# Keeping bf16 copies of the FFN and output-projection weights in DRAM for reuse, with DMA transposes for the first tiles of the last layer and merged store semaphores

A Trainium2 kernel in raw Bass for eight cores, reviewed for correctness before it was run.

## The reference

~~~python
import numpy as np
import jax
import jax.numpy as jnp
def _softmax(x, axis=-1):
    return jax.nn.softmax(x, axis=axis)
def _gelu(x):
    return jax.nn.gelu(x, approximate=True)
def _silu(x):
    return jax.nn.silu(x)
def _sigmoid(x):
    return jax.nn.sigmoid(x)
def _layernorm(x, axis=-1, eps=1e-5):
    m = jnp.mean(x, axis=axis, keepdims=True)
    v = jnp.var(x, axis=axis, keepdims=True)
    return (x - m) / jnp.sqrt(v + eps)
def _scatter_add(tgt, idx, src, axis=0):
    return tgt.at[idx].add(src)
def _segment_sum(src, seg, n):
    return jax.ops.segment_sum(src, seg, n)
kernel_name = 'mk_macaron_d1_jaxref_2048_daf3ff'
def setup_inputs(seed: int = 0):
    np.random.seed(seed)
    _w = jnp.asarray
    def _L0_attn_setup():
        import jax, jax.numpy as jnp
        import numpy as np
        HIDDEN = 2048
        NUM_HEADS = 16
        HEAD_DIM = 128
        BLOCK_SIZE = 64
        NUM_ACTIVE_BLOCKS = 4
        NEG_INF = -1e+30
        def _block_diagonal_additive_mask(seq_len: int) -> jnp.ndarray:
            bandwidth = NUM_ACTIVE_BLOCKS // 2
            bid = jnp.arange(seq_len) // BLOCK_SIZE
            active = jnp.abs(bid[:, None] - bid[None, :]) <= bandwidth
            return jnp.where(active, 0.0, NEG_INF).astype(jnp.float32)
        key = jax.random.key(seed)
        k0, k1, k2, k3, k4 = jax.random.split(key, 5)
        B, S = (2, 2048)
        scale = 1.0 / np.sqrt(HIDDEN)
        return {'hidden_states': jax.random.normal(k0, (B, S, HIDDEN), dtype=jnp.float32), 'Wq': jax.random.normal(k1, (HIDDEN, NUM_HEADS * HEAD_DIM), dtype=jnp.float32) * scale, 'Wk': jax.random.normal(k2, (HIDDEN, NUM_HEADS * HEAD_DIM), dtype=jnp.float32) * scale, 'Wv': jax.random.normal(k3, (HIDDEN, NUM_HEADS * HEAD_DIM), dtype=jnp.float32) * scale, 'Wo': jax.random.normal(k4, (NUM_HEADS * HEAD_DIM, HIDDEN), dtype=jnp.float32) * scale}
    _L0_attn_in = _L0_attn_setup()
    def _L0_ffn_setup():
        import jax, jax.numpy as jnp
        import numpy as np
        B, S, D, K, R = (4, 2048, 2048, 8, 64)
        key = jax.random.key(seed)
        ks = jax.random.split(key, 7)
        x = jax.random.normal(ks[0], (B, S, D), dtype=jnp.float32)
        U = jax.random.normal(ks[1], (K, D, R), dtype=jnp.float32) * 0.02
        V = jax.random.normal(ks[2], (K, R, D), dtype=jnp.float32) * 0.02
        W1 = jax.random.normal(ks[3], (D, D), dtype=jnp.float32) * 0.02
        b1 = jnp.zeros((D,), dtype=jnp.float32)
        W2 = jax.random.normal(ks[4], (D, K), dtype=jnp.float32) * 0.02
        b2 = jnp.zeros((K,), dtype=jnp.float32)
        return {'x': x, 'U': U, 'V': V, 'W1': W1, 'b1': b1, 'W2': W2, 'b2': b2}
    _L0_ffn_in = _L0_ffn_setup()
    _d = {
        "L0_attn_hidden_states": _L0_attn_in["hidden_states"],
        "L0_attn_Wq": _L0_attn_in["Wq"],
        "L0_attn_Wk": _L0_attn_in["Wk"],
        "L0_attn_Wv": _L0_attn_in["Wv"],
        "L0_attn_Wo": _L0_attn_in["Wo"],
        "L0_ffn_U": _L0_ffn_in["U"],
        "L0_ffn_V": _L0_ffn_in["V"],
        "L0_ffn_W1": _L0_ffn_in["W1"],
        "L0_ffn_b1": _L0_ffn_in["b1"],
        "L0_ffn_W2": _L0_ffn_in["W2"],
        "L0_ffn_b2": _L0_ffn_in["b2"],
    }
    _x0 = _d["L0_attn_hidden_states"]
    _d["L0_attn_hidden_states"] = jax.random.normal(jax.random.fold_in(jax.random.key(seed), 1), (4, 4096, 2048), dtype=_x0.dtype)
    del _x0
    return _d
def reference(L0_attn_hidden_states, L0_attn_Wq, L0_attn_Wk, L0_attn_Wv, L0_attn_Wo, L0_ffn_U, L0_ffn_V, L0_ffn_W1, L0_ffn_b1, L0_ffn_W2, L0_ffn_b2):
    def _L0_attn_ref(hidden_states, Wq, Wk, Wv, Wo):
        import jax, jax.numpy as jnp
        import numpy as np
        HIDDEN = 2048
        NUM_HEADS = 16
        HEAD_DIM = 128
        BLOCK_SIZE = 64
        NUM_ACTIVE_BLOCKS = 4
        NEG_INF = -1e+30
        def _block_diagonal_additive_mask(seq_len: int) -> jnp.ndarray:
            bandwidth = NUM_ACTIVE_BLOCKS // 2
            bid = jnp.arange(seq_len) // BLOCK_SIZE
            active = jnp.abs(bid[:, None] - bid[None, :]) <= bandwidth
            return jnp.where(active, 0.0, NEG_INF).astype(jnp.float32)
        B, S, _ = hidden_states.shape
        scaling = HEAD_DIM ** (-0.5)
        def split_heads(x):
            return x.reshape(B, S, NUM_HEADS, HEAD_DIM).transpose(0, 2, 1, 3)
        q = split_heads(hidden_states @ Wq)
        k = split_heads(hidden_states @ Wk)
        v = split_heads(hidden_states @ Wv)
        mask = _block_diagonal_additive_mask(S)
        scores = jnp.einsum('bhsd,bhtd->bhst', q, k) * scaling + mask[None, None]
        attn = jax.nn.softmax(scores.astype(jnp.float32), axis=-1).astype(q.dtype)
        out = jnp.einsum('bhst,bhtd->bhsd', attn, v)
        out = out.transpose(0, 2, 1, 3).reshape(B, S, NUM_HEADS * HEAD_DIM)
        return out @ Wo
    def _L0_ffn_ref(x, U, V, W1, b1, W2, b2):
        import jax, jax.numpy as jnp
        import numpy as np
        B, S, D, K, R = (4, 2048, 2048, 8, 64)
        h = jax.nn.relu(jnp.einsum('bsd,de->bse', x, W1) + b1)
        alpha = jax.nn.softmax(jnp.einsum('bse,ek->bsk', h, W2) + b2, axis=-1)
        vx = jnp.einsum('krd,bsd->bskr', V, x)
        uvx = jnp.einsum('kdr,bskr->bskd', U, vx)
        out = jnp.einsum('bsk,bskd->bsd', alpha, uvx)
        return out
    x = L0_attn_hidden_states
    x = x + 0.5 * _L0_ffn_ref(_layernorm(x, axis=-1), L0_ffn_U, L0_ffn_V, L0_ffn_W1, L0_ffn_b1, L0_ffn_W2, L0_ffn_b2)
    x = x + _L0_attn_ref(_layernorm(x, axis=-1), L0_attn_Wq, L0_attn_Wk, L0_attn_Wv, L0_attn_Wo)
    x = x + 0.5 * _L0_ffn_ref(_layernorm(x, axis=-1), L0_ffn_U, L0_ffn_V, L0_ffn_W1, L0_ffn_b1, L0_ffn_W2, L0_ffn_b2)
    return x
~~~

## The kernel before

This version passed the check below.

Parts that the change does not touch are left out, as marked.

~~~python
from collections import deque
from contextlib import ExitStack
import numpy as np
import ml_dtypes
import concourse.bass as bass
import concourse.mybir as mybir
from concourse.bass_utils import run_bass_kernel_spmd
F32 = mybir.dt.float32
BF16 = mybir.dt.bfloat16
AF = mybir.ActivationFunctionType
ALU = mybir.AluOpType
AX = mybir.AxisListType
BF = ml_dtypes.bfloat16
D = 2048
NT = 17
NQ = 16
NEG = -1.0e30
EPS = 1e-5
QSCALE = float(128 ** -0.5)
BLOCKS = [[(0, 1), (1, 2), (3, 2)], [(5, 2), (7, 1)], [(8, 3)], [(11, 3)], [(14, 3)]]
GROUPS = [(0, 3), (3, 2), (5, 3), (8, 3), (11, 3), (14, 3)]
QGROUPS = [(0, 3), (3, 2), (5, 3), (8, 3), (11, 3), (14, 2)]
NG = 6
GROUP_OF = {t: g for g, (a, n) in enumerate(GROUPS) for t in range(a, a + n)}
PAIRS = 8
ENGS = ("sync", "scalar", "vector", "tensor", "gpsimd")
# ... lines 27 to 31 left out
class Prog:
# ... lines 33 to 39 left out
    def stage(self, name):
        for eng, short in (("vector", "dve"), ("scalar", "act"), ("tensor", "pe"),
                           ("gpsimd", "pool")):
            self.done[eng] = self.new_sem(f"{short}_{name}")
    def wait(self, eng, *tokens):
        for tok in tokens:
            if tok is None:
                continue
# ... lines 48 to 50 left out
            self.waited[eng][id(sem)] = v
            self.queue[eng].append(("wait", sem, v))
    def op(self, eng, fn, *tokens):
        self.wait(eng, self.before.get(eng), *tokens)
        sem = self.done[eng]
        sem.n += 1
# ... lines 57 to 59 left out
    def mm(self, fn, last=False):
# ... lines 61 to 66 left out
        return (sem, sem.n)
    def dma(self, eng, sem, dst, src, *tokens):
        self.wait(eng, *tokens)
        sem.n += 16
        self.queue[eng].append(("op", lambda e: e.dma_start(dst, src), sem, 16))
        return (sem, sem.n)
    def dma_turn(self, sem, dst, src, *tokens):
        self.wait("sync", *tokens)
        sem.n += 16
        self.queue["sync"].append(("op", lambda e: e.dma_start_transpose(dst, src), sem, 16))
        return (sem, sem.n)
    def flush(self):
        with self.nc.Block() as blk:
            def body(lst):
                def run(e):
                    for kind, a, sem, v in lst:
                        if kind == "wait":
                            e.wait_ge(a.h, sem)
                        else:
                            ins = a(e)
                            if sem is not None:
                                ins.then_inc(sem.h, v)
                return run
            lists = {e: [(k, a, b, (c[0] if c else None)) for k, a, b, *c in self.queue[e]]
                     for e in ENGS}
            blk.sync(body(lists["sync"]))
            blk.scalar(body(lists["scalar"]))
            blk.vector(body(lists["vector"]))
            blk.tensor(body(lists["tensor"]))
            blk.gpsimd(body(lists["gpsimd"]))
class Pool:
    def __init__(self, buffers):
        self.free = deque((b, ()) for b in buffers)
    def take(self):
        return self.free.popleft()
    def give(self, b, *tokens):
        self.free.append((b, tokens))
class Banks:
    def __init__(self, handles):
# ... lines 106 to 112 left out
def build_nc():
    nc = bass.Bass("TRN2", target_bir_lowering=False)
    dx = nc.dram_tensor("x", [NT * 128, D], F32, kind="ExternalInput")
    dw1 = nc.dram_tensor("w1", [D, D], F32, kind="ExternalInput")
    dwq = nc.dram_tensor("wq", [PAIRS * 128, 4096], F32, kind="ExternalInput")
    dwk = nc.dram_tensor("wk", [PAIRS * 128, 4096], F32, kind="ExternalInput")
    dwv = nc.dram_tensor("wv", [PAIRS * 128, 4096], F32, kind="ExternalInput")
    dwo = nc.dram_tensor("wo", [4 * 128, 8192], F32, kind="ExternalInput")
    dvf = nc.dram_tensor("vflat", [128, 8192], F32, kind="ExternalInput")
    duf = nc.dram_tensor("uflat", [128, 8192], F32, kind="ExternalInput")
    dw2 = nc.dram_tensor("w2p", [128, 128], F32, kind="ExternalInput")
    db1 = nc.dram_tensor("b1t", [128, 16], F32, kind="ExternalInput")
    db2 = nc.dram_tensor("b2b", [128, 8], F32, kind="ExternalInput")
    didb = nc.dram_tensor("d_idb", [128, 128], BF16, kind="ExternalInput")
    dy = nc.dram_tensor("y", [NQ * 128, D], F32, kind="ExternalOutput")
    x1d = nc.dram_tensor("x1d", [NQ * 128, D], F32, kind="Internal")
    x2d = nc.dram_tensor("x2d", [NQ * 128, D], F32, kind="Internal")
    xn2d = nc.dram_tensor("xn2d", [NT * 128, D], BF16, kind="Internal")
    od = nc.dram_tensor("od", [NQ * 128, D], BF16, kind="Internal")
    ctx = ExitStack()
    base = (nc.sbuf_base + 31) // 32 * 32
    def at(name, off, cols, dt):
        return nc.alloc_sbuf_tensor_at(name, [128, cols], dt, offset=base + off)
    def psum(name, cols):
        return ctx.enter_context(nc.psum_tensor(name, [128, cols], F32))
    sems = {}
    def S(name):
        if name not in sems:
            sems[name] = Sem(ctx.enter_context(nc.semaphore(name)))
        return sems[name]
    p = Prog(nc, S)
    def view(t, off, *dims):
        if isinstance(t, bass.AP):
            off += t.offset
            t = t.tensor
        return bass.AP(t, off, [[t.ap().ap[0][0], 128], *[list(d) for d in dims]])
    W1a = [at(f"W1a{e}", 4096 * e, D, BF16) for e in range(16)]
    Va = at("Va", 65536, 8192, BF16)
    Ua = at("Ua", 81920, 8192, BF16)
    Xa = [at(f"Xa{s}", 98304 + 8192 * s, D, F32) for s in range(7)]
    xnTa = at("xnTa", 155648, 6 * D, BF16)
# ... lines 154 to 173 left out
    xslots = [139264, 49152, 57344, 98304, 106496, 114688, 65536, 90112]
    Xc = [at(f"Xc{i}", o, D, F32) for i, o in enumerate(xslots)]
    W1c = [at(f"W1c{s}", o, 8192, BF16) for s, o in enumerate((73728, 122880, 0, 16384))]
    Vc = at("Vc", 147456, 8192, BF16)
    Uc = at("Uc", 32768, 8192, BF16)
    xnTc = at("xnTc", 173056, 6 * D, BF16)
    xnc = [at(f"xnc{s}", 197632 + 4096 * s, D, BF16) for s in range(2)]
    hTc = [at(f"hTc{s}", 205824 + 768 * s, 384, BF16) for s in range(3)]
# ... lines 182 to 184 left out
    def tiny(name, cols, dt):
        size = cols * (4 if dt == F32 else 2)
        t = at(name, small[0], cols, dt)
        small[0] += (size + 31) // 32 * 32
# ... lines 189 to 200 left out
    R = [psum(f"R{i}", 512) for i in range(4)]
# ... lines 202 to 206 left out
    Sb = [pS, pX]
    def rows(dram, r):
        return dram[r * 128:(r + 1) * 128, :]
    p.stage("first")
    cst = {}
    for name, dst, src in (("idb", idb, didb), ("b1t", b1T, db1), ("b2b", B2b, db2)):
        cst[name] = p.dma("scalar", S("c_" + name), dst[:, :], src[:, :])
    cst["mhalf"] = p.op("vector", lambda e: e.memset(mhalf[:, :], -0.5))
    tbank = {"at": 0, "ended": [None, None]}
    def transposes(src_cols, n, tokens):
        b = tbank["at"]
        tbank["at"] = 1 - b
        p.wait("tensor", tbank["ended"][b], cst["idb"], *tokens)
        tok = None
        for j in range(n):
# ... lines 222 to 226 left out
    class Norm:
# ... lines 228 to 251 left out
        def apply_act(self, x, st_tok):
# ... lines 253 to 258 left out
            return b, tok
        def turn(self, b, tok, dst, place, tokens):
            for half in range(2):
                bank, done = transposes(
# ... lines 263 to 269 left out
            return end
        def turn_dma(self, sem, b, tok, dst, place, tokens):
            end = p.dma_turn(sem, view(dst, place * D, (128, 16), (1, 128)), b[:, :], tok, *tokens)
            self.xn.give(b, end)
            return end
    class Layer:
        def __init__(self, W1, W1tok, V, Vtok, U, Utok, xnT, hT, zt, zT, banks):
# ... lines 277 to 288 left out
            self.al = {}
        def w1(self, blk, i0, n, place, e, xtokens):
            i, bank, ended = self.banks.next()
            w = n * 128
            p.wait("tensor", self.W1tok[e], ended, *xtokens)
            slot, off = self.W1(e)
            for c in range(16):
# ... lines 296 to 309 left out
        def logits_of(self, blk, i0, n, e, h, relu):
            col = (blk % 2) * 40 + i0 * 8
            p.wait("tensor", relu, cst["w2p"], self.plg_ended)
            for t in range(n):
                tok = p.mm(lambda en, t=t: en.matmul(
# ... lines 315 to 337 left out
        def v(self, place):
            i, bank, ended = self.banks.next()
            p.wait("tensor", self.Vtok, ended)
            for c in range(16):
                o = place * D + c * 128
# ... lines 343 to 362 left out
        def u(self, zT, tok, x):
            for cg in range(4):
                i, bank, ended = self.banks.next()
                p.wait("tensor", self.Utok, tok, ended)
                for kc in range(4):
                    done = p.mm(lambda e, kc=kc, bank=bank, cg=cg: e.matmul(
# ... lines 369 to 376 left out
            return add
        def vu(self, blk, places, xs, added, hooks, filler=None):
            n = len(places)
            zT = {}
# ... lines 381 to 411 left out
    for e in range(16):
        W1atok.append(p.dma("gpsimd", S(f"w1a{e}"), W1a[e][:, :], rows(dw1, e)))
        if e == 0:
            cst["w2p"] = p.dma("gpsimd", S("c_w2p"), W2b[:, :], dw2[:, :])
    Vatok = p.dma("gpsimd", S("va"), Va[:, :], dvf[:, :])
    Uatok = p.dma("gpsimd", S("ua"), Ua[:, :], duf[:, :])
    for t in (5, 6):
        load_x(t, "sync", W1atok[14])
    first = Layer(lambda e: (W1a[e], 0), W1atok, Va, Vatok, Ua, Uatok, xnTa, hTa, zta, zTa, banks5)
    norm = Norm(Pool(xna))
    place = {t: t for t in range(5)}
# ... lines 423 to 426 left out
    x_add, x1_tok, x_last = {}, {}, {}
    ln2_b, xn2_tok = {}, {}
    pending = []
    def flush_ln():
# ... lines 431 to 438 left out
    def ln1_half(t):
        stat[t] = norm.shift(*norm.stats(xa(t), xa_tok[t], minus=True))
        flush_ln()
    def ln1_act(t):
        norm_b[t] = norm.apply_act(xa(t), stat[t])
    def ln1_turn(t):
        if t not in norm_b:
            flush_ln()
        free = [first.v_done[place[t]]] if t in before else []
        if t < 5 or t == 7:
            xnT_tok[t] = norm.turn(*norm_b[t], xnTa, place[t], free)
        else:
            xnT_tok[t] = norm.turn_dma(S(f"tx{place[t]}"), *norm_b[t], xnTa, place[t], free)
    def ln2(t, then=None):
        stat[t] = norm.stats(xa(t), x_add[t])
# ... lines 454 to 461 left out
    def ln2_store(t):
        if t not in ln2_b:
            flush_ln()
        b, tok = ln2_b[t]
        xn2_tok[t] = p.dma("sync", S(f"sxn{t % 5}"), rows(xn2d, t), b[:, :], tok)
        norm.xn.give(b, xn2_tok[t])
    def added_a(blk):
        t0 = BLOCKS[blk][0][0]
        def run(k, tok):
            t = t0 + k
            x_add[t] = tok
            if t < NQ:
                eng = "sync" if t < 14 else "gpsimd"
                x1_tok[t] = p.dma(eng, S(f"sx1{t % 7}_{eng}"), rows(x1d, t), xa(t)[:, :], tok)
        return run
    def tiles_a(blk):
        return range(BLOCKS[blk][0][0], BLOCKS[blk][-1][0] + BLOCKS[blk][-1][1])
    def w1a(blk, sub, e):
        t, n = BLOCKS[blk][sub]
        first.w1(blk, t - BLOCKS[blk][0][0], n, place[t], e, [xnT_tok[q] for q in range(t, t + n)])
    def call(f, *args):
        return lambda: f(*args)
    def vu_a(blk, hooks):
        ts = tiles_a(blk)
        filler = call(w1a, blk + 1, 0, 0) if blk + 1 < len(BLOCKS) else first_k
        first.vu(blk, [place[t] for t in ts], [xa(t) for t in ts], added_a(blk), hooks, filler)
    def at_hooks(pairs):
        hooks = {}
        for k, f in pairs:
            hooks.setdefault(k, []).append(f)
        return hooks
# ... lines 493 to 496 left out
            for f in hooks.pop(i, []):
                f()
        assert not hooks, hooks
    for t in range(3):
        ln1(t)
        flush_ln()
    ln1_turn(0)
    ln1(3)
    flush_ln()
    items = [(0, 0), (0, 1), (0, 2)]
    items += [(1, e) for e in range(3)] + [(s, e) for e in (3, 4) for s in (0, 1)]
    items += [(2, e) for e in range(5)]
    items += [(s, e) for e in range(5, 16) for s in range(3)]
    hooks = at_hooks([(1, call(ln1_turn, 1)), (1, call(ln1, 4)), (1, flush_ln), (2, call(ln1_turn, 2)),
                      (7, call(ln1_turn, 3)), (9, call(ln1_turn, 4)),
                      (36, call(ln1, 5)), (39, call(ln1, 6)), (41, flush_ln)])
    run_items(0, items, hooks)
    vu_a(0, at_hooks([(("v", 1), call(ln1_turn, 5)), (("v", 2), call(ln1_turn, 6))]))
    def ln2_load(t, new):
        ln2(t, call(load_x, new, "gpsimd"))
    for t in range(3):
        ln2_load(t, 7 + t)
    flush_ln()
    items = [(s, e) for s in (0, 1) for e in range(16)]
    hooks = at_hooks([
        (4, call(ln2_store, 0)), (7, call(ln2_store, 1)), (9, call(ln2_store, 2)),
        (9, call(ln1_half, 7)), (10, call(ln2_load, 3, 10)), (10, flush_ln),
        (11, call(ln1_act, 7)), (11, call(ln1_half, 8)), (13, call(ln1_turn, 7)),
        (13, call(ln2_load, 4, 11)), (13, flush_ln), (17, call(ln1_act, 8)),
        (18, call(ln2_store, 3)), (20, call(ln1_turn, 8)), (22, call(ln1_half, 9)),
        (23, call(ln2_store, 4)), (26, call(ln1_act, 9)), (27, call(ln1_half, 10)),
        (29, call(ln1_turn, 9)), (31, call(ln1_act, 10))])
    run_items(1, items, hooks)
    vu_a(1, at_hooks([(("v", 1), call(ln1_turn, 10))]))
    slab_tok = {}
    def load_slab(name, pr, part, *tokens):
        s = pr % 2
        dst, src = {"k": (wkS, dwk), "q": (wqS, dwq), "v": (wvS, dwv)}[name]
        a, b = (0, 4096) if part is None else (part * 512, part * 512 + 512)
        if pr == 1:
            tokens += x_last[{"k": 14, "q": 15, "v": 16}[name]]
        slab_tok[(name, pr)] = p.dma("gpsimd", S(f"w{name}{s}"), dst[s][:, a:b],
                                     rows(src, pr)[:, a:b], *tokens)
    xn2T_tok = {}
    def load_xn2T(t, *tokens):
        xn2T_tok[GROUP_OF[t]] = [p.dma_turn(
            S(f"lxn{GROUP_OF[t]}"), view(xn2T, t * D, (128, 16), (1, 128)), rows(xn2d, t),
            xn2_tok[t], *tokens)]
    def turn_xn2(t, *tokens):
        if t not in ln2_b:
            flush_ln()
        b, tok = ln2_b[t]
        end = p.dma_turn(S(f"tx{place[t]}"), view(xn2T, t * D, (128, 16), (1, 128)), b[:, :],
                         tok, *tokens)
        xn2T_tok.setdefault(GROUP_OF[t], []).append(end)
        norm.xn.give(b, end)
    kq_end = {}
    q_end = {}
    v_end = {}
    proj_done = {}
    banks3 = Banks(R[:3])
    def proj(kind, pr, g, k, banks=banks3):
        s = pr % 2
        a, n = GROUPS[g] if kind != "q" else QGROUPS[g]
        w = n * 128
        i, bank, ended = banks.next()
        p.wait("tensor", slab_tok[(kind, pr)], *xn2T_tok[g], ended)
        if kind == "v":
            t = a + k
            for c in range(16):
                o = t * D + c * 128
                tok = p.mm(lambda e, c=c, o=o: e.matmul(
# ... lines 569 to 573 left out
            v_end[(pr, g)] = end
        else:
            wS = wkS[s] if kind == "k" else wqS[s]
            for c in range(16):
                tok = p.mm(lambda e, c=c: e.matmul(
                    bank[:, 0:w], wS[:, c * 256 + k * 128: c * 256 + (k + 1) * 128],
                    view(xn2T, a * D + c * 128, (D, n), (1, 128)),
                    start=(c == 0), stop=(c == 15)), last=(c == 15))
            if kind == "k":
                o = k * NT * 128 + a * 128
                end = p.op("scalar", lambda e: e.copy(Kb[s][:, o:o + w], bank[:, 0:w]), tok,
                           *(x_last[13] if pr == 0 else xn2T_tok[4] + xn2T_tok[5]))
                kq_end[(pr, g)] = end
            else:
                o = k * NQ * 128 + a * 128
                if (pr, g) == (0, 0):
                    end = p.op("scalar", lambda e: e.activation(
                        Qb[s][:, o:o + w], bank[:, 0:w], AF.Copy, scale=QSCALE), tok)
                else:
                    end = p.op("vector", lambda e: e.tensor_scalar_mul(
                        Qb[s][:, o:o + w], bank[:, 0:w], QSCALE), tok)
                q_end[(pr, g)] = end
        banks.ended[i] = end
        proj_done[(pr, g)] = tok
    def first_k():
        for k in range(2):
            proj("k", 0, 0, k, banks5)
    for blk in range(2, len(BLOCKS)):
        prev = list(tiles_a(blk - 1))
        nxt = [t for t in range(tiles_a(blk)[-1] + 1, min(tiles_a(blk)[-1] + 4, NT))]
        last_blk = blk == len(BLOCKS) - 1
        def free_then(t):
            ln2(t, call(load_x, t + 7, "gpsimd") if t + 7 < NT else None)
        def slab_part(name, t, part, blk=blk, e=0):
            load_slab(name, 0, part, *x_last[t], first.w1_done[(blk, e - 1)])
        pairs = []
        for i, t in enumerate(prev):
            pairs.append(((0, 0, 3)[i], call(free_then, t)))
            if t < 11:
                pairs.append((3 + 2 * i, call(ln2_store, t)))
        for i, t in enumerate(nxt):
            pairs.append(((5, 7, 9)[i], call(ln1, t)))
            pairs.append((9 + 2 * i, call(ln1_turn, t)))
        pairs.append((5 if last_blk else 10, flush_ln))
        if blk == len(BLOCKS) - 2:
            pairs += [(8 + i, lambda i=i: slab_part("k", 10, i, e=8 + i)) for i in range(8)]
        if last_blk:
            pairs += [(3 + i, lambda i=i: slab_part("q", 11, i, e=3 + i)) for i in range(8)]
            pairs += [(8 + i, lambda i=i: slab_part("v", 12, i, e=8 + i)) for i in range(8)]
            pairs += [(t + 2, lambda t=t: load_xn2T(t, first.w1_done[(blk, t)]))
                      for t in range(9)]
        run_items(blk, [(0, e) for e in range(16)], at_hooks(pairs))
        vu_a(blk, {})
        if last_blk:
            for t in (9, 10):
                load_xn2T(t, first.w1_done[(blk, 15)])
            for t in (11, 12, 13):
                turn_xn2(t, first.w1_done[(blk, 15)])
    last_v = first.v_done[place[16]]
    p.stage("attention")
    ln2(14)
    ln2(15)
    flush_ln()
    events = {}
    slot = [0]
    S_ended = [[tbank["ended"][1 - tbank["at"]]], [banks5.ended[4], first.plg_ended]]
    O_ended = [banks5.ended[3]]
    banks3.ended = banks5.ended[:3]
    banks3.at = banks5.at % 3
    ost_store = [None] * 3
    ost_tok = {}
    pn_free = [None] * 3
    pt_read = [None] * 4
    for b in range(3):
        p.op("vector", lambda e, b=b: e.memset(Pn[b][:, :], 0.0))
    units = [0]
    last_unit = {}
    def unit(pr, t):
        s = pr % 2
        u = units[0]
        units[0] += 1
        b = u % 2
        j0 = 1 if t == 0 else 0
        c0 = j0 * 128
        w = 384 - c0
        g_k = GROUP_OF[t + 1]
        a = att[b]
        kept = {}
        def scores():
            bank = Sb[b]
            p.wait("tensor", *[kq_end[(pr, g)] for g in range(g_k + 1)], q_end[(pr, GROUP_OF[t])],
                   *S_ended[b])
            key = (t - 1) * 128 + c0
            for h in range(2):
                tok = p.mm(lambda e, h=h: e.matmul(
# ... lines 669 to 671 left out
                    start=True, stop=True), last=(h == 1))
            p.op("vector", lambda e: e.memset(
                bass.AP(bank, 320, [[1024, 64], [512, 2], [1, 64]]), NEG), tok)
            if j0 == 0:
                p.op("vector", lambda e: e.memset(
                    bass.AP(bank, 64 * 1024, [[1024, 64], [512, 2], [1, 64]]), NEG), tok)
            mx = p.op("vector", lambda e: e.reduce_max(
                a[:, 0:2], view(bank, c0, (512, 2), (1, w)), AX.X, negate=True), tok)
            for h in range(2):
                ex = p.op("scalar", lambda e, h=h: e.activation(
# ... lines 682 to 686 left out
        def weights():
            p.op("vector", lambda e: e.reciprocal(a[:, 4:6], a[:, 2:4]), kept["ex"])
            for h in range(2):
                kept["nm"] = p.op("vector", lambda e, h=h: e.tensor_scalar_mul(
                    Pn[u % 3][:, h * 384 + c0:(h + 1) * 384],
                    Praw[b][:, h * 384 + c0:(h + 1) * 384], a[:, 4 + h:5 + h]), pn_free[u % 3])
        def turn():
            d = u % 4
            kept["pt"] = pn_free[u % 3] = p.dma_turn(
                S(f"pt{d}"), view(PTs[d], 0, (128, 6), (1, 128)), Pn[u % 3][:, :], kept["nm"],
                pt_read[d])
        def values():
            p.wait("tensor", kept["pt"], O_ended[0], *[v_end[(pr, g)] for g in range(g_k + 1)])
            for h in range(2):
                for j in range(j0, 3):
                    o = (t - 1 + j) * 256 + h * 128
                    tok = p.mm(lambda e, h=h, j=j, o=o: e.matmul(
                        R[3][:, h * 128:(h + 1) * 128], Vb[s][:, o:o + 128],
                        PTs[u % 4][:, (h * 3 + j) * 128:(h * 3 + j + 1) * 128],
                        start=(j == j0), stop=(j == 2)), last=(h == 1 and j == 2))
            pt_read[u % 4] = tok
            last_unit[pr] = tok
            g = GROUP_OF[t]
            a, n = QGROUPS[g]
            o = (pr * NG + g) % 3
            O_ended[0] = p.op("vector", lambda e: e.tensor_copy(
                ost[o][:, (t - a) * 256:(t - a + 1) * 256], R[3][:, 0:256]), tok, ost_store[o])
            if t == a + n - 1:
                dst = bass.AP(od, a * 128 * D + 2 * pr * 128,
                              [[D, 128], [128 * D, n], [1, 256]])
                ost_store[o] = p.dma("sync", S(f"so{o}"), dst,
                                     view(ost[o], 0, (256, n), (1, 256)), O_ended[0])
                ost_tok.setdefault(g, []).append(ost_store[o])
        return scores, weights, turn, values
    def between():
        for f in events.pop(slot[0], []):
            f()
        slot[0] += 1
    def plan(k, f):
        events.setdefault(k, []).append(f)
    def start_unit(k, pr, t):
        scores, weights, turn, values = unit(pr, t)
        def weigh():
            weights()
            turn()
        plan(k + 7, values)
        plan(k + 1, weigh)
        plan(k, scores)
    ready_after = [(0, 2), (2, 4), (4, 7), (7, 10), (10, 13), (13, 16)]
    def next_units(pr, g, k):
        for i, t in enumerate(range(*ready_after[g])):
            start_unit(k + 2 * i, pr, t)
    wo_tok = [None] * 4
    def load_wo(cg, part, *tokens):
        a = part * 1024
        wo_tok[cg] = p.dma("gpsimd", S(f"wo{cg}"), Wo[cg][:, a:a + 1024],
                           rows(dwo, cg)[:, a:a + 1024], *tokens)
    x_ready = {}
    o_tok = {}
    o_ended = [None, None]
    wo_done = {}
    def load_x1(t, eng, *tokens):
        x_ready[t] = p.dma(eng, S(f"dxc{t % 8}_{eng}"), Xc[t % 8][:, :], rows(x1d, t), x1_tok[t], *tokens)
    def load_o(t, eng):
        g = GROUP_OF[t]
        place = (g % 2) * 3 + t - QGROUPS[g][0]
        o_tok[t] = p.dma(eng, S(f"lo{place}_{eng}"), Ob[:, place * D:(place + 1) * D], rows(od, t),
                         o_ended[g % 2], *ost_tok[g])
    def early_o(t):
        o_ended[0] = o_ended[1] = last_unit[PAIRS - 2]
        load_o(t, "gpsimd")
    parts_due = deque()
    for pr in range(PAIRS):
        assert not parts_due
        if pr < PAIRS - 1:
            parts_due.extend((q, pr + 1, i) for i in range(8) for q in "kqv")
        for g in range(NG):
            if pr == PAIRS - 1 and g in (0, 2, 3, 5):
                parts_due.extend(({0: 0, 2: 1, 3: 2, 5: 3}[g], i) for i in range(8))
            work = [("k", 0), ("k", 1), ("q", 0), ("q", 1)]
            work += [("v", k) for k in range(GROUPS[g][1])]
            for n, (kind, k) in enumerate(work):
                if (kind, pr, g) != ("k", 0, 0):
                    proj(kind, pr, g, k)
                if pr < PAIRS - 1 and g > 0 and n % 2 == 0:
                    for q in range(2 if n == 0 else 1):
                        if parts_due:
                            load_slab(*parts_due.popleft(), proj_done[(pr, g)])
                if pr == PAIRS - 1 and parts_due:
                    load_wo(*parts_due.popleft(), proj_done[(pr, g)])
                if pr == 0 and g == 0:
                    if n == 3:
                        ln2(16)
                        flush_ln()
                        turn_xn2(14, last_v)
                    if n == 5:
                        turn_xn2(15, last_v)
                    if n == 6:
                        turn_xn2(16, last_v)
                between()
            next_units(pr, g, slot[0])
            if pr == PAIRS - 1 and g == 1:
                for t in range(3):
                    plan(slot[0] + 9 + 3 * t, call(early_o, t))
                plan(slot[0] + 18, call(load_x1, 0, "gpsimd", proj_done[(PAIRS - 2, NG - 1)]))
            if pr == PAIRS - 1 and g == 2:
                for t in (3, 4):
                    plan(slot[0] + 14 + 3 * (t - 3), call(early_o, t))
    p.stage("output")
    end7 = proj_done[(PAIRS - 1, NG - 1)]
    load_x1(1, "sync", proj_done[(PAIRS - 1, 4)])
    for t in range(2, 7):
        load_x1(t, "sync", end7)
    x2_add = {}
    x2_tok = {}
    def wo_piece(t, cg):
        g = GROUP_OF[t]
        i, bank, ended = banks3.next()
        p.wait("tensor", wo_tok[cg], o_tok[t], ended)
        place = (g % 2) * 3 + t - QGROUPS[g][0]
        for h in range(16):
            o = place * D + h * 128
            tok = p.mm(lambda e, h=h, o=o: e.matmul(
                bank[:, :], Ob[:, o:o + 128], Wo[cg][:, h * 512:(h + 1) * 512],
                start=(h == 0), stop=(h == 15)), last=(h == 15))
        xs = Xc[t % 8][:, cg * 512:(cg + 1) * 512]
        x2_add[t] = p.op("vector", lambda e: e.tensor_add(xs, xs, bank[:, :]), tok, x_ready[t])
        banks3.ended[i] = x2_add[t]
        wo_done[cg] = o_ended[g % 2] = tok
    def store_x2(t):
        x2_tok[t] = p.dma("sync", S(f"sx2{t % 8}"), rows(x2d, t), Xc[t % 8][:, :], x2_add[t])
        load_x1(t + 8, "gpsimd", x2_tok[t])
    W1ctok = [None] * 16
    def load_w1c(s, *tokens):
        src = bass.AP(dw1, s * 512 * D, [[D, 128], [128 * D, 4], [1, D]])
        tok = p.dma("gpsimd", S(f"w1c{s}"), view(W1c[s], 0, (D, 4), (1, D)), src, *tokens)
        for e in range(4 * s, 4 * s + 4):
            W1ctok[e] = tok
    while parts_due:
        load_wo(*parts_due.popleft())
    for cg in range(4):
        for t in range(3):
            wo_piece(t, cg)
            between()
    while events:
        between()
    attn_end = [last_unit[PAIRS - 1], *[x for x in ost_store]]
    load_x1(7, "sync", *attn_end)
    load_w1c(0, *attn_end)
    for t in (5, 6, 7):
        load_o(t, "scalar")
    for t in range(3):
        store_x2(t)
    for t in range(3, 11):
        g = GROUP_OF[t]
        if t == QGROUPS[g][0] and g > 1:
            for q in range(QGROUPS[g + 1][0], sum(QGROUPS[g + 1])):
                load_o(q, "scalar")
        for cg in range(4):
            wo_piece(t, cg)
        if t < 8:
            store_x2(t)
    for t in (14, 15):
        load_o(t, "scalar")
    norm_c = Norm(Pool(xnc))
    tbank["ended"] = [S_ended[0][0]] * 2
    norm_c_b, xnTc_tok = {}, {}
    ORDER = [3, 4, 5, 0, 2, 1]
    place_c = {}
    for i, g in enumerate(ORDER):
        for k in range(QGROUPS[g][1]):
            place_c[QGROUPS[g][0] + k] = (i % 2) * 3 + k
    v_done_c = {}
    def ln3(t):
        x = Xc[slot_c[t]]
        st = norm_c.stats(x, x2_add[t])
        flush_ln()
        def apply():
            norm_c_b[t] = norm_c.apply(x, st)
        pending.append(apply)
    def ln3_turn(t):
        if t not in norm_c_b:
            flush_ln()
        free = [v_done_c.get(place_c[t])]
        if 8 <= t < 11:
            xnTc_tok[t] = norm_c.turn(*norm_c_b[t], xnTc, place_c[t], free)
        else:
            xnTc_tok[t] = norm_c.turn_dma(S(f"tc{place_c[t]}"), *norm_c_b[t], xnTc, place_c[t], free)
    slot_c = {t: t % 8 for t in range(8, NQ)}
    hooks = at_hooks([(0, call(ln3, 8)), (1, call(ln3, 9)), (3, call(ln3_turn, 8)),
                      (4, call(ln3, 10)), (6, call(ln3_turn, 9)), (8, call(ln3_turn, 10))])
    n = 0
    for cg in range(4):
        for t in range(11, NQ):
            wo_piece(t, cg)
            for f in hooks.pop(n, []):
                f()
            n += 1
        if cg < 3:
            load_w1c(cg + 1, wo_done[cg])
    Vctok = p.dma("gpsimd", S("vc"), Vc[:, :], dvf[:, :], *o_ended)
    Uctok = p.dma("gpsimd", S("uc"), Uc[:, :], duf[:, :], wo_done[3])
    p.stage("last")
    final = Layer(lambda e: (W1c[e // 4], (e % 4) * D), W1ctok, Vc, Vctok, Uc, Uctok,
                  xnTc, hTc, ztc, zTc, banks5)
    final.v_done = v_done_c
    banks5.ended = [*banks3.ended, O_ended[0], S_ended[1][0]]
    final.plg_ended = S_ended[1][0]
    y_tok = []
    successor = {8: 0, 9: 1, 10: 2, 11: 5, 12: 6, 13: 7, 14: 3, 15: 4}
    def qtiles(g):
        return range(QGROUPS[g][0], sum(QGROUPS[g]))
    def done_c(g):
        def run(k, tok):
            t = QGROUPS[g][0] + k
            s = slot_c[t]
            y = p.dma("sync", S(f"sy{s}"), rows(dy, t), Xc[s][:, :], tok)
            y_tok.append(y)
            if t in successor:
                q = successor[t]
                slot_c[q] = s
                x2_add[q] = p.dma("gpsimd", S(f"dxc{s}_gpsimd"), Xc[s][:, :], rows(x2d, q), x2_tok[q], y)
        return run
    def w1c(i, e):
        ts = list(qtiles(ORDER[i]))
        final.w1(i, 0, len(ts), place_c[ts[0]], e, [xnTc_tok[t] for t in ts])
    for i, g in enumerate(ORDER):
        ts = list(qtiles(g))
        nxt = list(qtiles(ORDER[i + 1])) if i + 1 < NG else []
        first_at = 1 if i < 2 else 5
        pairs = []
        for k, t in enumerate(nxt):
            pairs.append((first_at + 2 * k, call(ln3, t)))
            pairs.append((first_at + 3 + 2 * k + (len(ts) == 2) * (1 + k), call(ln3_turn, t)))
        hooks = at_hooks(pairs)
        for e in range(16):
            if i == 0 or e > 0:
                w1c(i, e)
            for f in hooks.pop(e, []):
                f()
        assert not hooks, hooks
        final.vu(i, [place_c[t] for t in ts], [Xc[slot_c[t]] for t in ts], done_c(g), {},
                 call(w1c, i + 1, 0) if i + 1 < NG else None)
    p.wait("sync", *y_tok)
    p.flush()
    ctx.close()
    return nc
def _host_inputs(L0_attn_hidden_states, L0_attn_Wq, L0_attn_Wk, L0_attn_Wv,
# ... lines 935 to 937 left out
    def by_columns(w, n):
        w = np.asarray(w, dtype=np.float32).reshape(-1, 128, w.shape[1] // n, n)
        return np.ascontiguousarray(w.transpose(2, 1, 0, 3)).reshape(w.shape[2] * 128, -1)
    w1 = by_columns(L0_ffn_W1, 128)
    wq = by_columns(L0_attn_Wq, 256)
    wk = by_columns(L0_attn_Wk, 256)
    wv = by_columns(L0_attn_Wv, 256)
    wo = by_columns(L0_attn_Wo, 512)
    U = np.asarray(L0_ffn_U, dtype=np.float32)
    V = np.asarray(L0_ffn_V, dtype=np.float32)
# ... lines 948 to 955 left out
    idb = np.eye(128, dtype=BF)
    shared = dict(w1=w1, wq=wq, wk=wk, wv=wv, wo=wo, vflat=vflat, uflat=uflat,
                  w2p=w2p, b1t=b1t, b2b=b2b, d_idb=idb)
    in_maps = []
    for core in range(8):
        b, half = core // 2, core % 2
        xc = x[b, 0:2176] if half == 0 else x[b, 1920:4096][::-1]
        m = dict(shared)
        m["x"] = np.ascontiguousarray(xc)
        in_maps.append(m)
    return in_maps
_NC_CACHE = {}
def kernel(**inputs):
# ... lines 969 to 974 left out
    for core in range(8):
        b, half = core // 2, core % 2
        part = res.results[core]["y"]
        y[b, half * 2048:(half + 1) * 2048] = part if half == 0 else part[::-1]
    return y
~~~

## The change

The second FFN and the output projection use weights that were so far read as float32 and cast while loading. This version writes the bf16 W1, V and U tiles back to DRAM from SBUF during the first FFN, and casts Wo to bf16 in DRAM during idle slots of the attention pairs, so that the late loads move half the bytes and need no cast. The normalised tiles 8 to 10 of the last layer are now transposed by DMA like the others, which takes that work off TensorE. The output stores reuse the x2 store semaphores, which makes room for the new ones.

~~~diff
--- before.py
+++ after.py
@@ -127,8 +127,12 @@
     dy = nc.dram_tensor("y", [NQ * 128, D], F32, kind="ExternalOutput")
     x1d = nc.dram_tensor("x1d", [NQ * 128, D], F32, kind="Internal")
     x2d = nc.dram_tensor("x2d", [NQ * 128, D], F32, kind="Internal")
     xn2d = nc.dram_tensor("xn2d", [NT * 128, D], BF16, kind="Internal")
+    w1b = nc.dram_tensor("w1b", [D, D], BF16, kind="Internal")
+    vb = nc.dram_tensor("vb", [128, 8192], BF16, kind="Internal")
+    ub = nc.dram_tensor("ub", [128, 8192], BF16, kind="Internal")
+    wob = nc.dram_tensor("wob", [4 * 128, 8192], BF16, kind="Internal")
     od = nc.dram_tensor("od", [NQ * 128, D], BF16, kind="Internal")
     ctx = ExitStack()
     base = (nc.sbuf_base + 31) // 32 * 32
     def at(name, off, cols, dt):
@@ -511,8 +515,15 @@
                       (7, call(ln1_turn, 3)), (9, call(ln1_turn, 4)),
                       (36, call(ln1, 5)), (39, call(ln1, 6)), (41, flush_ln)])
     run_items(0, items, hooks)
     vu_a(0, at_hooks([(("v", 1), call(ln1_turn, 5)), (("v", 2), call(ln1_turn, 6))]))
+    copy_tok = {}
+    def copy_w1(e):
+        copy_tok["w1"] = p.dma("scalar", S("w1b"), rows(w1b, e), W1a[e][:, :], W1atok[e])
+    def copy_vu(i):
+        dst, src, tok = ((vb, Va, Vatok), (ub, Ua, Uatok))[i // 4]
+        a = (i % 4) * 2048
+        copy_tok["vu"] = p.dma("scalar", S("vub"), dst[:, a:a + 2048], src[:, a:a + 2048], tok)
     def ln2_load(t, new):
         ln2(t, call(load_x, new, "gpsimd"))
     for t in range(3):
         ln2_load(t, 7 + t)
@@ -524,9 +535,10 @@
         (11, call(ln1_act, 7)), (11, call(ln1_half, 8)), (13, call(ln1_turn, 7)),
         (13, call(ln2_load, 4, 11)), (13, flush_ln), (17, call(ln1_act, 8)),
         (18, call(ln2_store, 3)), (20, call(ln1_turn, 8)), (22, call(ln1_half, 9)),
         (23, call(ln2_store, 4)), (26, call(ln1_act, 9)), (27, call(ln1_half, 10)),
-        (29, call(ln1_turn, 9)), (31, call(ln1_act, 10))])
+        (29, call(ln1_turn, 9)), (31, call(ln1_act, 10))]
+        + [(3 + 4 * i - i // 7, call(copy_vu, i)) for i in range(8)])
     run_items(1, items, hooks)
     vu_a(1, at_hooks([(("v", 1), call(ln1_turn, 10))]))
     slab_tok = {}
     def load_slab(name, pr, part, *tokens):
@@ -540,15 +552,15 @@
     xn2T_tok = {}
     def load_xn2T(t, *tokens):
         xn2T_tok[GROUP_OF[t]] = [p.dma_turn(
             S(f"lxn{GROUP_OF[t]}"), view(xn2T, t * D, (128, 16), (1, 128)), rows(xn2d, t),
-            xn2_tok[t], *tokens)]
+            xn2_tok[t], copy_tok["w1"], copy_tok["vu"], *tokens)]
     def turn_xn2(t, *tokens):
         if t not in ln2_b:
             flush_ln()
         b, tok = ln2_b[t]
         end = p.dma_turn(S(f"tx{place[t]}"), view(xn2T, t * D, (128, 16), (1, 128)), b[:, :],
-                         tok, *tokens)
+                         tok, copy_tok["w1"], copy_tok["vu"], *tokens)
         xn2T_tok.setdefault(GROUP_OF[t], []).append(end)
         norm.xn.give(b, end)
     kq_end = {}
     q_end = {}
@@ -614,8 +626,10 @@
         for i, t in enumerate(nxt):
             pairs.append(((5, 7, 9)[i], call(ln1, t)))
             pairs.append((9 + 2 * i, call(ln1_turn, t)))
         pairs.append((5 if last_blk else 10, flush_ln))
+        if blk in (2, 3):
+            pairs += [(2 * i + 1, call(copy_w1, 8 * (blk - 2) + i)) for i in range(8)]
         if blk == len(BLOCKS) - 2:
             pairs += [(8 + i, lambda i=i: slab_part("k", 10, i, e=8 + i)) for i in range(8)]
         if last_blk:
             pairs += [(3 + i, lambda i=i: slab_part("q", 11, i, e=3 + i)) for i in range(8)]
@@ -643,8 +657,10 @@
     ost_store = [None] * 3
     ost_tok = {}
     pn_free = [None] * 3
     pt_read = [None] * 4
+    p.wait("vector", copy_tok["vu"])
+    p.wait("scalar", copy_tok["vu"])
     for b in range(3):
         p.op("vector", lambda e, b=b: e.memset(Pn[b][:, :], 0.0))
     units = [0]
     last_unit = {}
@@ -736,12 +752,17 @@
     def next_units(pr, g, k):
         for i, t in enumerate(range(*ready_after[g])):
             start_unit(k + 2 * i, pr, t)
     wo_tok = [None] * 4
+    wo_casts = deque((cg, part) for cg in range(4) for part in range(8))
+    def cast_wo(cg, part, *tokens):
+        a = part * 1024
+        copy_tok["wo"] = p.dma("gpsimd", S("wob"), rows(wob, cg)[:, a:a + 1024],
+                               rows(dwo, cg)[:, a:a + 1024], *tokens)
     def load_wo(cg, part, *tokens):
         a = part * 1024
         wo_tok[cg] = p.dma("gpsimd", S(f"wo{cg}"), Wo[cg][:, a:a + 1024],
-                           rows(dwo, cg)[:, a:a + 1024], *tokens)
+                           rows(wob, cg)[:, a:a + 1024], copy_tok["wo"], *tokens)
     x_ready = {}
     o_tok = {}
     o_ended = [None, None]
     wo_done = {}
@@ -771,8 +792,10 @@
                 if pr < PAIRS - 1 and g > 0 and n % 2 == 0:
                     for q in range(2 if n == 0 else 1):
                         if parts_due:
                             load_slab(*parts_due.popleft(), proj_done[(pr, g)])
+                if pr < PAIRS - 1 and g == 0 and n < 5 and wo_casts:
+                    cast_wo(*wo_casts.popleft(), proj_done[(pr, g)])
                 if pr == PAIRS - 1 and parts_due:
                     load_wo(*parts_due.popleft(), proj_done[(pr, g)])
                 if pr == 0 and g == 0:
                     if n == 3:
@@ -817,10 +840,11 @@
         x2_tok[t] = p.dma("sync", S(f"sx2{t % 8}"), rows(x2d, t), Xc[t % 8][:, :], x2_add[t])
         load_x1(t + 8, "gpsimd", x2_tok[t])
     W1ctok = [None] * 16
     def load_w1c(s, *tokens):
-        src = bass.AP(dw1, s * 512 * D, [[D, 128], [128 * D, 4], [1, D]])
-        tok = p.dma("gpsimd", S(f"w1c{s}"), view(W1c[s], 0, (D, 4), (1, D)), src, *tokens)
+        src = bass.AP(w1b, s * 512 * D, [[D, 128], [128 * D, 4], [1, D]])
+        tok = p.dma("gpsimd", S(f"w1c{s}"), view(W1c[s], 0, (D, 4), (1, D)), src, copy_tok["w1"],
+                    *tokens)
         for e in range(4 * s, 4 * s + 4):
             W1ctok[e] = tok
     while parts_due:
         load_wo(*parts_due.popleft())
@@ -867,12 +891,9 @@
     def ln3_turn(t):
         if t not in norm_c_b:
             flush_ln()
         free = [v_done_c.get(place_c[t])]
-        if 8 <= t < 11:
-            xnTc_tok[t] = norm_c.turn(*norm_c_b[t], xnTc, place_c[t], free)
-        else:
-            xnTc_tok[t] = norm_c.turn_dma(S(f"tc{place_c[t]}"), *norm_c_b[t], xnTc, place_c[t], free)
+        xnTc_tok[t] = norm_c.turn_dma(S(f"tc{place_c[t]}"), *norm_c_b[t], xnTc, place_c[t], free)
     slot_c = {t: t % 8 for t in range(8, NQ)}
     hooks = at_hooks([(0, call(ln3, 8)), (1, call(ln3, 9)), (3, call(ln3_turn, 8)),
                       (4, call(ln3, 10)), (6, call(ln3_turn, 9)), (8, call(ln3_turn, 10))])
     n = 0
@@ -883,10 +904,10 @@
                 f()
             n += 1
         if cg < 3:
             load_w1c(cg + 1, wo_done[cg])
-    Vctok = p.dma("gpsimd", S("vc"), Vc[:, :], dvf[:, :], *o_ended)
-    Uctok = p.dma("gpsimd", S("uc"), Uc[:, :], duf[:, :], wo_done[3])
+    Vctok = p.dma("gpsimd", S("vc"), Vc[:, :], vb[:, :], copy_tok["vu"], *o_ended)
+    Uctok = p.dma("gpsimd", S("uc"), Uc[:, :], ub[:, :], copy_tok["vu"], wo_done[3])
     p.stage("last")
     final = Layer(lambda e: (W1c[e // 4], (e % 4) * D), W1ctok, Vc, Vctok, Uc, Uctok,
                   xnTc, hTc, ztc, zTc, banks5)
     final.v_done = v_done_c
@@ -899,9 +920,9 @@
     def done_c(g):
         def run(k, tok):
             t = QGROUPS[g][0] + k
             s = slot_c[t]
-            y = p.dma("sync", S(f"sy{s}"), rows(dy, t), Xc[s][:, :], tok)
+            y = p.dma("sync", S(f"sx2{s}"), rows(dy, t), Xc[s][:, :], tok)
             y_tok.append(y)
             if t in successor:
                 q = successor[t]
                 slot_c[q] = s
~~~

## The check

The check is the build for the chip, then a run in the instruction-level simulator with its race detector on. The run must end, and the outputs must be finite and agree with the reference within bounds. The ways it can end:

A. it passes
B. a data race: two accesses to the same memory (SBUF, PSUM or DRAM) that nothing orders, a PSUM bank conflict among them
C. a semaphore race: a wait that different increments can meet, or an increment or clear that is not ordered with a wait and can change what the wait sees
D. deadlock or hang: instructions wait on each other for ever, whether the build finds the cycle, the simulator stops, or the run times out
E. NaN or inf turns up in an output or on the way
F. wrong values: finite, but they differ from the reference by more than the check allows
G. a read of memory that was never written or still holds another tile's data, or an access out of bounds
H. the build refuses the kernel: no space, an operand or instruction that the hardware rules do not allow, or a check of the builder such as low-precision accumulation
I. the chip stops the program with an error

## The review, before the run

**SBUF sources of the copies (most risk).** `copy_w1` and `copy_vu` add DMA reads of W1a (0–65536) and Va/Ua (65536–98304), which attention later overwrites.
- The waits on `w1_done[(blk, t)]` and `last_v` suggest that xn2T tile t lies over W1a[t] and tile 16 over the start of Va. Both writers, `load_xn2T` and `turn_xn2`, now wait for `copy_tok["w1"]` and `copy_tok["vu"]`.
- The W1 copies are traced in blocks 2 and 3, and the first `load_xn2T` in block 4. Its W1 token is therefore the full 16·16 = 256.
- Attention scratch over Va/Ua is first written by vector or scalar, and both queues wait for `copy_tok["vu"]` before the `Pn` memsets. `PTs` is written by sync after `kept["nm"]`, a vector op behind that wait.
- The slab loads wait on `x_last[10..12]` and `x_last[14..16]`, so they sit in Xa slots 0–5. Kb[0] waits on `x_last[13]`, Xa slot 6. Neither touches the copied range, so `first_k` before the new waits is safe.

**Counts and completeness.**
- W1: hooks at `2 * i + 1` are 1..15 of 16 items, twice, covering e = 0..15.
- V/U: hooks 3, 7, 11, 15, 19, 23, 27, 30 of 32 items. Four 2048-column parts each fill 8192 columns. The total is 128.
- Wo: 7 pairs × 5 slots = 35 ≥ 32, so casting ends in pair 6. `load_wo` runs only in pair 7 or later and waits for 512.
- Each new semaphore is waited on only at its final total, so no partial sum of unordered completions can satisfy a wait. The slab loads already share a semaphore among a pair's parts.

**DRAM order.** w1b, vb, ub and wob are each read behind the matching token: `load_w1c`, `Vctok`, `Uctok`, `load_wo`. Every region is fully written first.

**Layouts and dtypes.**
- `w1b` repeats dw1's row order, so the element offsets in `load_w1c` stay right.
- The SBUF-to-DRAM copies are bf16 to bf16 on scalar. The casting DMA is on gpsimd, where the Trainium skill's DMA page requires casts to be. Values are rounded once, as before.

**Semaphore reuse `sx2{s}`.**
- `store_x2` brings each to 16. gpsimd waits for that in `load_x1(t + 8, "gpsimd", x2_tok[t])`.
- That load feeds `x_ready`, `x2_add` and finally the y store, so the second increment cannot overtake the first wait.
- y gives 32. gpsimd waits for 32 before reloading the slot, and the successor's y gives 48.
- The later `x2_tok[q]` wait for 16 was already met on gpsimd. The final sync waits have the old shape, 16 higher.

**DMA transposes for tiles 8–10.**
- `free` is `[None]` here, so nothing explicit guards places 0–2 of xnTc (173056–185344). The sizes place the second Kb/Qb/Vb set there, last read by PE in pair 7.
- `turn_dma` waits for the apply, which follows `x2_add[8]`, hence the PE work of `wo_piece(8, …)`, hence all attention matmuls.
- The sync queue also passed `load_x1(7, "sync", *attn_end)`.
- The two xnc buffers come back with the DMA token, and the next apply waits on it. Take and give order over hooks 0–8 never empties the pool.
- `tc0` to `tc2` are next raised behind `v_done_c`, after PE consumed the first value.
- All transposes stay on the sync queue, one stream.
- `tbank["ended"]` still carries `S_ended[0][0]` for any later PE transpose.

**Deadlock.** Every wait names a token created earlier in one sequential trace, and each queue runs in trace order, so no cycle arises. No wait exceeds the increments issued.

**Build.** Three semaphores are added and eight `sy` ones dropped. Tensor and semaphore names such as `w1b` coincide but are different kinds of object.

**Least trust.** The overlays of attention scratch on Va/Ua, whose addresses are not shown. The queue-wide waits cover any vector or scalar writer.

A 89%, B 4%, C 2%, D 1%, E 0.5%, F 1%, G 0.5%, H 1.5%, I 0.5%

Forecast: A

## The result

The version passed the check. It also gave the right result on a Trainium2 chip.

## An earlier try

An earlier version of this change failed with a semaphore race:

~~~text
SemaphoreRace: Pool (I-21373) increments semaphore 177:wob from 64 to 80 and is not ordered after SP (I-325)'s wait for it >= 64, which can be met by Pool (I-21363) (incremented it to 16), Pool (I-21364) (incremented it to 32), Pool (I-21366) (incremented it to 48), Pool (I-21368) (incremented it to 64) and also by Pool (I-21364) (incremented it to 32), Pool (I-21366) (incremented it to 48), Pool (I-21368) (incremented it to 64) and this update: on hardware the wait may pass after either.
~~~

From that version to this one:

~~~diff
--- before.py
+++ after.py
@@ -547,25 +547,25 @@
         a, b = (0, 4096) if part is None else (part * 512, part * 512 + 512)
         if pr == 1:
             tokens += x_last[{"k": 14, "q": 15, "v": 16}[name]]
         slab_tok[(name, pr)] = p.dma("gpsimd", S(f"w{name}{s}"), dst[s][:, a:b],
                                      rows(src, pr)[:, a:b], *tokens)
     xn2T_tok = {}
     def load_xn2T(t, *tokens):
         xn2T_tok[GROUP_OF[t]] = [p.dma_turn(
             S(f"lxn{GROUP_OF[t]}"), view(xn2T, t * D, (128, 16), (1, 128)), rows(xn2d, t),
-            xn2_tok[t], *copy_tok.values(), *tokens)]
+            xn2_tok[t], copy_tok["w1"], copy_tok["vu"], *tokens)]
     def turn_xn2(t, *tokens):
         if t not in ln2_b:
             flush_ln()
         b, tok = ln2_b[t]
         end = p.dma_turn(S(f"tx{place[t]}"), view(xn2T, t * D, (128, 16), (1, 128)), b[:, :],
-                         tok, *copy_tok.values(), *tokens)
+                         tok, copy_tok["w1"], copy_tok["vu"], *tokens)
         xn2T_tok.setdefault(GROUP_OF[t], []).append(end)
         norm.xn.give(b, end)
     kq_end = {}
     q_end = {}
     v_end = {}
     proj_done = {}
     banks3 = Banks(R[:3])
     def proj(kind, pr, g, k, banks=banks3):
         s = pr % 2
~~~

## Why

Every new DMA reader or writer has a token between it and the next user of the same bytes, and every new semaphore is waited on only at its final value. The earlier try shows that the second condition matters.

**Wait values.**
- The earlier try spread `*copy_tok.values()` into `load_xn2T` and `turn_xn2`. `copy_tok` is a dict that grows and changes while the program is traced.
- In pair 0, group 0, `cast_wo` runs for n = 0, 1, 2, 3 before `turn_xn2(14, last_v)` is called at n == 3. `copy_tok["wo"]` then stands at 4 · 16 = 64, so sync received a wait for `wob` >= 64.
- The cast at n = 4 raises `wob` to 80. It depends on `proj_done[(pr, g)]` and not on that sync wait.
- The tool printed exactly this: a wait for >= 64 that the first four casts can meet, or a set that includes the fifth. The transpose did not need Wo at all.
- The fix names the two needed entries, `copy_tok["w1"], copy_tok["vu"]`. Both are final by then: 16 W1 copies give 256 and 8 V/U copies give 128, all traced before block 4.
- The only remaining wait on `wob` is in `load_wo`, in pair 7 or later. Five casts per pair give 30 by the end of pair 5, and the last two fall in pair 6. That makes 32 · 16 = 512, with no later increment.

**Sources overwritten while being copied.**
- xn2T takes 17 · 2048 · 2 = 69632 bytes. If it starts at offset 0, it covers all of W1a and the first 4096 bytes of Va. Its writers wait for both copy tokens.
- The vector and scalar writes of attention scratch traced after block 4 come behind `p.wait("vector", copy_tok["vu"])` and `p.wait("scalar", copy_tok["vu"])`. The `PTs` transposes on sync wait for `kept["nm"]`, a vector op behind that wait. `first_k` writes Kb[0] on scalar before these waits; it waits for `x_last[13]`, so Kb[0] is inferred to lie clear of Va and Ua.
- Without these waits, `w1_done` and `last_v` order only the TensorE readers, and a copy could still be reading. That variant was not run.

**Merged store semaphores.**
- `store_x2` takes each `sx2{s}` to 16, the first y store to 32 and the successor's to 48.
- The risky wait is `x2_tok[q]` >= 16 in `done_c`. Tile 11 names q = 5, while tile 13's y store raises `sx25` to 32.
- It is harmless because gpsimd already waited for 16 in `load_x1(t + 8, "gpsimd", x2_tok[t])`, for all eight slots. `Prog.wait` records the value per engine in `self.waited`. The lines that would skip a repeated wait are left out, so the skip is inferred.
- The y store of a slot also follows that first reload, which waits for 16, so the increment to 32 cannot stand in for the one to 16. Whether the race detector would object to a repeated wait if another engine issued the reload was not run.

**Transposes of tiles 8 to 10.**
- Their `free` list holds only None. The order comes from the apply token, which follows `x2_add[8]` and so TensorE's work after attention.
- Sync had also passed `load_x1(7, "sync", *attn_end)`.
- The second use of places 0 to 2 waits for `v_done_c`.

**DRAM copies.** `load_w1c`, `Vctok`, `Uctok` and `load_wo` each wait for the full total of the copy they read.

**Not settled.** The addresses of the attention buffers are left out, so which of them lie over Va and Ua is inferred. No run drops a single one of the new waits, so it is not shown that each is necessary.

## On a chip

The version also gave the right result on a Trainium2 chip, so nothing is open for that run; one correct run does not show the behaviour under other DMA timings, and no timing is shown. The Trainium skill's DMA page warns that transposes in flight from two streams can silently corrupt both outputs; in the code shown, all of them, the newly converted ones included, go through `dma_turn` on the sync queue.

## The review in hindsight

The forecast was right. The deciding step was "Each new semaphore is waited on only at its final total, so no partial sum of unordered completions can satisfy a wait", backed by the counts 256, 128 and 512. The earlier try broke that very property, with a wait at 64 of 512.

The review also found the reason why merging `sy` into `sx2` is safe: "The later `x2_tok[q]` wait for 16 was already met on gpsimd." It did not say that the successor map crosses slots. Tile 11's successor 5 waits on the semaphore that tile 13's store raises, a crossing that the argument has to cover; the earlier gpsimd wait covers it, and no run drops that wait.

Some overlay statements, such as "The sizes place the second Kb/Qb/Vb set there", rest on addresses that are left out. They were inferred from the waits and sizes, and the review named the overlays of attention scratch on Va/Ua as the least trusted.

## What to carry to other kernels

When several DMAs count on one semaphore, list every place that waits on it and check that each waits for the final total, or that the next increment is ordered after the wait or cannot stand in for one that the wait counts. Be wary of code that waits on "all tokens so far" from a dict or list that still grows: it can pick up intermediate counts of streams it does not need. When a copy adds a new reader to an old buffer, look for every later writer of those bytes and check that it is ordered after the copy's completion, since waits made for the old readers need not cover the new one.
